# Two-layer equivariant graph network with attention over groups of edges

A Trainium2 kernel in raw Bass, and a series of changes to it. Each change is traced through the code, then its result is given.

A node stage walks seven chunks of seven 128-row tiles and writes projected features to the DRAM tables `src_tab` and `dst_tab`. Layer 0 then takes the 200000 edges in 391 groups of 512; `schedule` calls every engine's `step` for each group, and `now`, `mid` and `late` select work on group g (and the loading of group g + 1), g - 1 and g - 2, with many buffers held in two slots. Within a group the sync engine loads radial and angular data, the gpsimd engine gathers node rows and forms `edge`, the tensor engine runs six `weigh` matmuls through two halves of `pW`, the vector engine multiplies them into `blocks`, and `add_block` sums the messages in PSUM. Node and edge stages of the same style follow and produce the output. Within a block, ordering between engines is by hand-placed semaphores, with wait values computed from counts such as the group, the chunk, the window and the slot's use count.

## The inputs

The reference program's inputs, by name, type and shape:

~~~text
x: float32 [6250, 160]
src: int32 [200000]
dst: int32 [200000]
edge_attr_16: float32 [200000, 16]
edge_attr_4: float32 [200000, 4]
node_vec1: float32 [6250, 1]
L0_gnn_gamma_s: float32 [64]
L0_gnn_beta_s: float32 [64]
L0_gnn_gamma_v: float32 [32]
L0_gnn_Ws_src: float32 [64, 64]
L0_gnn_Wv_src: float32 [32, 32]
L0_gnn_Ws_dst: float32 [64, 64]
L0_gnn_Wv_dst: float32 [32, 32]
L0_gnn_W_rbf: float32 [16, 224]
L0_gnn_W_alpha: float32 [96, 64]
L0_gnn_alpha_dot: float32 [1, 4, 16]
L0_gnn_Ws_val: float32 [96, 64]
L0_gnn_Wv_val: float32 [128, 32]
L0_gnn_Wg: float32 [64, 32]
L0_gnn_w2_ss: float32 [64]
L0_gnn_w2_sv: float32 [64]
L0_gnn_w2_vs: float32 [32]
L0_gnn_w2_vv0: float32 [32]
L0_gnn_w2_vv1: float32 [32]
L0_gnn_Ws_vlin: float32 [96, 64]
L0_gnn_Wv_vlin: float32 [128, 32]
L0_gnn_Wps: float32 [64, 64]
L0_gnn_Wpv: float32 [32, 32]
L1_gnn_Wfc1: float32 [16, 64]
L1_gnn_Wfc2: float32 [64, 192]
L1_gnn_Wsc0: float32 [64, 64]
L1_gnn_Wsc1: float32 [32, 32]
L1_gnn_Wl1_0: float32 [64, 64]
L1_gnn_Wl1_1: float32 [32, 32]
L1_gnn_Wl2_s: float32 [96, 64]
L1_gnn_Wl2_v: float32 [96, 32]
L1_gnn_Wa: float32 [96, 1]
~~~

## The kernel

This version passes the check below. Parts that the changes do not touch are left out, as marked.

~~~python
import math
from contextlib import ExitStack
import numpy as np
import concourse.bass as bass
from concourse import mybir
F32 = mybir.dt.float32
I32 = mybir.dt.int32
ALU = mybir.AluOpType
ACT = mybir.ActivationFunctionType
AX = mybir.AxisListType
P = 128
N_NODES, N_EDGES = 6250, 200000
CS, CV, NB, HEADS, AS, AV = 64, 32, 16, 4, 16, 8
D = CS + 3 * CV
TILES = 4
GE = TILES * P
NG = -(-N_EDGES // GE)
NG_PAD = 392
GROUP_ROWS = 98
NT = -(-N_NODES // P)
CH = 7
NCH = NT // CH
NODES_PAD = NT * P
STATE_ROWS = 50 * P
HW = 1 + AS + 3 * AV
SW = HEADS * (1 + HW)
QW = CS + 1 + 3 * CV + 1
LEAST = -1e30
EPS = 1e-5
R2, R3 = 1 / math.sqrt(2.0), 1 / math.sqrt(3.0)
MAX_W = 50 * NG_PAD
class Chain:
    def __init__(self, eng, sem, per_round):
        self.eng, self.sem, self.per, self.base, self.k = eng, sem, per_round, 0, 0
    def begin(self, round_):
        self.base, self.k = round_ * self.per, 0
    def end(self):
        assert self.k == self.per, self.k
# ... lines 39 to 42 left out
def wait_apart(eng, sem, value, tick):
    eng.wait_ge(sem, value)
    eng.sem_inc(tick, 1)
# ... lines 46 to 50 left out
def program(nc, ctx, A, out):
    def sb(name, shape, dt=F32):
        return ctx.enter_context(nc.sbuf_tensor(name, shape, dt))
    def sem(name):
        return ctx.enter_context(nc.semaphore(name))
    def dram(name, shape, dt=F32):
        return nc.dram_tensor(name, shape, dt, kind="Internal").ap()
    src_tab = dram("src_tab", (NODES_PAD, D))
    dst_tab = dram("dst_tab", (NODES_PAD, D))
    f_tab = dram("f_tab", (NODES_PAD, CS + D))
    state = dram("state", (STATE_ROWS, SW))
    sums = dram("sums", (STATE_ROWS, QW))
    group_dram = dram("group_dram", (2, NG_PAD))
    ident = sb("ident", [P, P])
    iota_row = sb("iota_row", [P, P])
    iota_col = sb("iota_col", [P, 1])
    least_bc = sb("least_bc", [P, NG_PAD])
    window_from = sb("window_from", [1, NG_PAD + 8], I32)
    least_i = sb("least_i", [1, NG_PAD], I32)
    idx_all = sb("idx_all", [P, NG_PAD, 2 * TILES], I32)
    keep = sb("keep", [P, NT, D])
    w_edge = sb("w_edge", [P, 3, P])
    w_msg = sb("w_msg", [P, 6, 256])
    w_val = sb("w_val", [P, 5, D])
    adot = sb("adot", [P, HEADS * AS])
    gam_s = sb("gam_s", [P, CS])
    bet_s = sb("bet_s", [P, CS])
    gam_v = sb("gam_v", [P, CV])
    w_n0s = sb("w_n0s", [64, 2 * CS])
    w_n0v = sb("w_n0v", [96, 6 * CV])
    w_n1s = sb("w_n1s", [64, 2 * CS])
    w_n1v = sb("w_n1v", [96, 6 * CV])
    w_out_a = sb("w_out_a", [P, D])
    w_out_b = sb("w_out_b", [CV, D])
    w_fc1 = sb("w_fc1", [NB, 64])
    w_f01 = sb("w_f01", [64, P])
    w_f3 = sb("w_f3", [64, 96])
    w_f2 = sb("w_f2", [64, 96])
    w_c1 = sb("w_c1", [P, 97])
    w_c2 = sb("w_c2", [96, 65])
    w_c3 = sb("w_c3", [96, 96])
    attr = sb("attr", [P, NT])
    psum = [ctx.enter_context(nc.psum_tensor(f"bank_pair_{i}", [P, 1024], F32)) for i in range(4)]
    def heads(ap):
        return ap.rearrange("p (h c) -> p h c", h=HEADS)
    with ExitStack() as sx:
        def tmp(name, shape, dt=F32):
            return sx.enter_context(nc.sbuf_tensor(name, shape, dt))
# ... lines 99 to 105 left out
        fac5 = tmp("fac5", [P, 5])
        dst_g = tmp("dst_g", [GROUP_ROWS, NG_PAD // GROUP_ROWS, GE], I32)
        ext_i = tmp("ext_i", [GROUP_ROWS, 2, NG_PAD // GROUP_ROWS])
        row = tmp("row", [1, 2, NG_PAD])
# ... lines 110 to 117 left out
        with nc.Block() as block:
            @block.sync
            def _(sp):
                sp.dma_start(dst_g[:], A["dst_rows"].rearrange("(c p) e -> p c e", p=GROUP_ROWS)).then_inc(s_dst, 16)
                sp.wait_ge(s_zero, 1)
                def put(to, frm):
                    sp.dma_start(to, frm).then_inc(s_load, 16)
                    n_load[0] += 16
                put(idx_all[:], A["idx"].rearrange("g p c -> p g c"))
                put(adot[:], A["alpha_dot"].partition_broadcast(P))
                put(gam_s[:], A["gamma_s"].partition_broadcast(P))
                put(bet_s[:], A["beta_s"].partition_broadcast(P))
                put(gam_v[:], A["gamma_v"].partition_broadcast(P))
                put(attr[:], A["node_attr"])
                Wr = A["W_rbf"]
                o_ss, o_sv, o_vs, o_vv0, o_vv1 = 0, CS, 2 * CS, 2 * CS + CV, 2 * CS + 2 * CV
                def edge_rows(k):
                    return slice(NB * k, NB * k + NB)
                def edge_block(b):
                    return lambda k: (slice(64 * (b % 2) + NB * k, 64 * (b % 2) + NB * k + NB), b // 2)
                first, second = edge_block(0), edge_block(1)
                put(w_edge[first(0) + (slice(0, 64),)], Wr[:, o_ss:o_ss + 64])
                put(w_edge[first(1) + (slice(64, 128),)], Wr[:, o_sv:o_sv + 64])
                put(w_edge[second(2) + (slice(0, 64),)], Wr[:, o_sv:o_sv + 64])
                put(w_edge[second(3) + (slice(64, 128),)], Wr[:, o_sv:o_sv + 64])
                for j in range(3):
                    c = (slice(32 * j, 32 * j + 32),)
                    put(w_edge[edge_block(2)(j + 1) + c], Wr[:, o_vv0:o_vv0 + 32])
                    put(w_edge[edge_block(3)(0) + c], Wr[:, o_vs:o_vs + 32])
                    put(w_edge[edge_block(4)((j + 1) % 3 + 1) + c], Wr[:, o_vv1:o_vv1 + 32])
                    put(w_edge[edge_block(5)((j + 2) % 3 + 1) + c], Wr[:, o_vv1:o_vv1 + 32])
                Wa, Ws, Wv = A["W_alpha"], A["Ws_val"], A["Wv_val"]
                put(w_msg[0:64, 0, 96:160], Ws[0:64, :])
                put(w_msg[0:64, 0, 192:256], Wa[0:64, :])
                put(w_msg[64:128, 0, 0:32], Wv[0:64, :])
                put(w_msg[0:64, 1, 32:64], Wv[0:64, :])
                put(w_msg[64:128, 1, 64:96], Wv[0:64, :])
                for j in range(3):
                    r = slice(32 * j, 32 * j + 32)
                    u, w = 32 * ((j + 2) % 3), 32 * ((j + 1) % 3)
                    put(w_msg[r, 2, 96:160], Ws[64:96, :])
                    put(w_msg[r, 2, 192:256], Wa[64:96, :])
                    put(w_msg[r, 3, r], Wv[64:96, :])
                    put(w_msg[r, 4, u:u + 32], Wv[96:128, :])
                    put(w_msg[r, 5, w:w + 32], Wv[96:128, :])
                put(val_t[:, 0:64], A["Ws_val_t"][:, 0:64])
# ... lines 164 to 178 left out
                for j in range(3):
                    r = slice(32 * j, 32 * j + 32)
                    q = slice(96 + 32 * j, 128 + 32 * j)
                    put(w_n0v[r, r], A["Wv_src"])
# ... lines 183 to 211 left out
                sp.dma_start(row[:], group_dram.rearrange("k g -> (k g)").unsqueeze(0).rearrange("o (k g) -> o k g", k=2)).then_inc(s_row, 16)
                sp.dma_start(least_bc[:], group_dram[0, :].partition_broadcast(P)).then_inc(s_meta, 16)
                sp.wait_ge(s_init, 1)
                for i in range(5):
# ... lines 216 to 221 left out
            def _(pool):
                pool.memset(ident[:], 0.0).then_inc(s_ident, 1)
                pool.iota(iota_i[:], [[1, P]], base=0, channel_multiplier=0).then_inc(s_ident, 1)
                pool.iota(iota_ci[:], [[1, 1]], base=0, channel_multiplier=1).then_inc(s_ident, 1)
                pool.wait_ge(s_ident, 3)
                pool.affine_select(out=ident[:], in_=ident[:], compare_op=ALU.not_equal, fill=1.0, base=0,
                                   pattern=[[-1, P]], channel_multiplier=1).then_inc(s_ident, 1)
                pool.tensor_copy(iota_row[:], iota_i[:]).then_inc(s_ident, 1)
                pool.tensor_copy(iota_col[:], iota_ci[:]).then_inc(s_ident, 1)
            @block.tensor
            def _(pe):
                pe.wait_ge(s_load, n_load[0])
                nc.tensor.matmul(psum[0][0:64, 0:32], val_t[:, 0:64], wg[:], start=True, stop=True)
                nc.tensor.matmul(psum[0][0:96, 512:544], val_t[:, 64:160], wg[:], start=True, stop=True).then_inc(s_gate, 1)
            @block.vector
            def _(dve):
# ... lines 238 to 290 left out
    def project_pe(pe, it, node, w_s, w_v, S):
# ... lines 292 to 298 left out
        for t in range(CH):
# ... lines 300 to 303 left out
            nc.tensor.matmul(bank[:, 512:704], S["ntv"][:, t * P:(t + 1) * P], w_v[:], start=True,
                             stop=True).then_inc(S["pj"], 1)
    def project_act(act, it, both, S):
        act.wait_ge(S["tr"], it + 1)
# ... lines 308 to 316 left out
    def chunk_rows(table, it):
        return table.rearrange("(c t p) f -> c p t f", t=CH, p=P)[bass.ds(it, 1), :, :, :].rearrange("c p t f -> (c p) t f")
    with ExitStack() as sx:
        def tmp(name, shape, dt=F32):
            return sx.enter_context(nc.sbuf_tensor(name, shape, dt))
# ... lines 322 to 328 left out
        S = {n: sem("n0_" + n) for n in ("x", "var", "std", "node", "tr", "trc", "pj", "pjc", "ch", "tick", "out")}
# ... lines 330 to 333 left out
            def _(sp):
                with sp.Fori(0, NCH) as it:
                    sp.dma_start(x_in[:], chunk_rows(A["x"], it)).then_inc(S["x"], 16)
                    sp.wait_ge(S["pjc"], it * CH + CH)
                    for k, table in enumerate((src_tab, dst_tab)):
                        sp.dma_start(chunk_rows(table, it), both[:, k, :, :]).then_inc(S["out"], 16)
                    wait_apart(sp, S["out"], it * 32 + 32, S["tick"])
# ... lines 341 to 368 left out
            def _(act):
                with act.Fori(0, NCH) as it:
                    for k in range(3):
                        act.wait_ge(S["var"], it * 3 + k + 1)
                        nc.scalar.activation(stats[:, 1, :], stats[:, 1, :], ACT.Sqrt).then_inc(S["std"], 1)
                    project_act(act, it, both, S)
            @block.tensor
            def _(pe):
                with pe.Fori(0, NCH) as it:
                    project_pe(pe, it, node, w_n0s, w_n0v, S)
# ... lines 379 to 408 left out
def schedule(step):
    def run(eng):
        step(0, 0, 0, True, False, False)
        step(1, 1, 0, True, True, False)
        with eng.Fori(1, NG // 2) as i:
            step(i * 2, 0, i, True, True, True)
            step(i * 2 + 1, 1, i, True, True, True)
        for g in range(NG // 2 * 2, NG):
            step(g, g % 2, g // 2, True, True, True)
        step(NG, NG % 2, NG // 2, False, True, True)
        step(NG + 1, (NG + 1) % 2, (NG + 1) // 2, False, False, True)
    return run
def mid_use(slot, use):
    return use if slot == 1 else use - 1
def group_of(ap, g):
    return ap[g] if isinstance(g, int) else ap[bass.ds(g, 1)].squeeze(0)
def layer0(nc, ctx, A, K):
    (ident, iota_row, iota_col, least_bc, window_from, idx_all, w_edge, w_msg, w_val, adot, psum, state,
     src_tab, dst_tab) = (K[n] for n in (
        "ident", "iota_row", "iota_col", "least_bc", "window_from", "idx_all", "w_edge", "w_msg", "w_val",
        "adot", "psum", "state", "src_tab", "dst_tab"))
    s = {n: ctx.enter_context(nc.semaphore("l0_" + n)) for n in (
        "edge0", "edge1", "wide0", "wide1", "got0", "got1", "summed", "scaled", "turned", "turned_copied",
        "logit_turned", "logit_copied", "value_turned", "weighted", "block_done", "message", "tanh", "relu",
        "gated", "gate", "logit", "logit_step", "value_block", "value", "top", "top_at_edge", "top_read", "far",
        "shifted", "expd", "value_scaled", "rescale", "factors", "window_sum", "merged", "win_step", "dst0", "dst1",
        "state_in", "state_out", "tick", "tick_v", "tick_s", "indexed", "scalars", "at_node", "first_masks",
        "dst_taken", "related", "more_at", "more_masks", "more_dst", "more_step")}
    heads = K["heads"]
    with ExitStack() as sx:
        def tmp(name, shape, dt=F32):
            return sx.enter_context(nc.sbuf_tensor(name, shape, dt))
        idx = [tmp(f"idx{i}", [P, 2 * TILES], I32) for i in range(2)]
        got_src = [tmp(f"got_src{i}", [P, TILES, D]) for i in range(2)]
        got_dst = [tmp(f"got_dst{i}", [P, TILES, D]) for i in range(2)]
        msg = [tmp(f"msg{i}", [P, TILES, CS + D]) for i in range(2)]
        rbf4 = [tmp(f"rbf4{i}", [P, GE]) for i in range(2)]
        y16 = [tmp(f"y16{i}", [P, GE]) for i in range(2)]
        edge = [tmp(f"edge{i}", [P, GE]) for i in range(2)]
        y_all = [tmp(f"y_all{i}", [P, 4, GE]) for i in range(2)]
        y_quad = [tmp(f"y_quad{i}", [P, GE]) for i in range(2)]
        dst_bc = [tmp(f"dst_bc{i}", [P, GE], I32) for i in range(2)]
        sT2 = tmp("sT2", [P, GE])
        vT = tmp("vT", [96, GE])
        blocks = tmp("blocks", [P, 6, GE])
        th = tmp("th", [P, TILES, 96])
        rl = tmp("rl", [P, TILES, 64])
        lg = tmp("lg", [P, TILES, 64])
        gated = [tmp(f"gated{i}", [P, TILES, 256]) for i in range(2)]
        gates = tmp("gates", [P, TILES, CV])
        logits = [tmp(f"logits{i}", [P, TILES * HEADS]) for i in range(2)]
        logit_bc = [tmp(f"logit_bc{i}", [P, HEADS, GE]) for i in range(2)]
        vblocks = tmp("vblocks", [P, 5, GE])
        far = tmp("far", [P, GE])
        at_node = [tmp(f"at_node{i}", [P, GE]) for i in range(2)]
        to_node = [tmp(f"to_node{i}", [P, TILES, P]) for i in range(2)]
        M = {"at_node": at_node, "to_node": to_node, "iota_row": iota_row, "dst_more": tmp("dst_more", [P, GE], I32),
# ... lines 466 to 468 left out
             "down": tmp("down", [P, 1])}
        junk = tmp("junk", [P, HEADS, GE], mybir.dt.bfloat16)
        top = tmp("top", [P, HEADS])
        shift = tmp("shift", [P, TILES * HEADS])
# ... lines 473 to 475 left out
        diff = tmp("diff", [P, 2 * HEADS])
        fac = tmp("fac", [P, 2 * HEADS])
        part = tmp("part", [P, 2, HEADS * HW])
        pT, pW, pM, pV = psum
        messages = pM[:].rearrange("p (t c) -> p t c", t=TILES)
        def value_tile(t):
            o = 512 * (t // 2) + D * (t % 2)
            return pV[:, o:o + D]
        win = pV[:, 320:320 + HEADS * HW]
        top_edge = pV[:, 512 + 320:512 + 320 + TILES * HEADS]
        ebank = lambda b: pW[:, 512 * (b % 2):512 * (b % 2) + 512]
        with nc.Block() as block:
            @block.sync
            def _(sp):
                def load_edge(g, slot):
                    for k in range(8):
                        rows = slice(NB * k, NB * k + NB)
                        sp.dma_start(rbf4[slot][rows, :], group_of(A["rbf"], g)).then_inc(s[f"edge{slot}"], 16)
                        sp.dma_start(y16[slot][rows, :], group_of(A["y"], g)[k % 4, :].partition_broadcast(NB)).then_inc(s[f"edge{slot}"], 16)
                def load_dst(g, slot):
                    sp.dma_start(dst_bc[slot][:], group_of(A["dst_rows"], g).partition_broadcast(P)).then_inc(s[f"dst{slot}"], 16)
                def load_more_dst(g, w):
                    wait_apart(sp, s["more_at"], w, s["tick_s"])
                    sp.dma_start(M["dst_more"][:], group_of(A["dst_rows"], g).partition_broadcast(P)).then_inc(s["more_dst"], 16)
                def step(g, slot, use, now, mid, late):
                    if now:
                        if not mid:
                            load_edge(0, 0)
                            load_dst(0, 0)
                        else:
                            wait_apart(sp, s["scaled"], g, s["tick_s"])
                        load_edge(g + 1, 1 - slot)
                        if mid:
                            wait_apart(sp, s["at_node"], g, s["tick_s"])
                        load_dst(g + 1, 1 - slot)
                        if late:
                            wait_apart(sp, s["value_block"], g * 5 - 5, s["tick_s"])
                        y = group_of(A["y"], g)
                        sp.dma_start(y_all[slot][:], y.partition_broadcast(P)).then_inc(s[f"wide{slot}"], 16)
                        for k in range(4):
                            sp.dma_start(y_quad[slot][32 * k:32 * k + 32, :], y[k, :].partition_broadcast(32)).then_inc(s[f"wide{slot}"], 16)
                    window_rows(nc, sp, g, mid, late, window_from, K["least_i"], state, st_in, st_out, s,
                                load_more_dst)
                sp.sem_inc(s["state_out"], 16)
                schedule(step)(sp)
                total = sp.value_load(window_from[0:1, NG:NG + 1], min_val=1, max_val=MAX_W)
                wait_apart(sp, s["state_out"], total * 16 + 16, s["tick_s"])
                sp.wait_ge(s[f"dst{NG % 2}"], 16 * (NG // 2 + 1))
            @block.gpsimd
            def _(pool):
                def wait(sm, value):
                    wait_apart(pool, sm, value, s["tick"])
                def gather(g, slot, use, fresh):
                    if not fresh:
                        wait(s[f"got{slot}"], use * 128)
                    pool.tensor_copy(idx[slot][:], idx_all[:, bass.ds(g, 1), :].rearrange("p a c -> p (a c)")).then_inc(s["indexed"], 1)
                    wait(s["indexed"], g + 1)
                    if not fresh:
                        wait(s["summed"], g - 1)
                    for t in range(TILES):
                        for buf, table, c in ((got_src, src_tab, t), (got_dst, dst_tab, TILES + t)):
                            pool.indirect_dma_start(
                                out=buf[slot][:, t, :], out_offset=None, in_=table[:, :],
                                in_offset=bass.IndirectOffsetOnAxis(ap=idx[slot][:, c:c + 1], axis=0)
                            ).then_inc(s[f"got{slot}"], 16)
                def combine(g, slot, use, fresh):
                    wait(s[f"got{slot}"], use * 128 + 128)
                    if not fresh:
                        wait(s["turned"], g - 1)
                    twice = [P, TILES, 2, CS]
                    pool.tensor_tensor(msg[slot][:, :, 0:2 * CS].rearrange("p t (k c) -> p t k c", k=2),
                                       got_src[slot][:, :, 0:CS].unsqueeze(2).broadcast_to(twice),
                                       got_dst[slot][:, :, 0:CS].unsqueeze(2).broadcast_to(twice), ALU.add)
                    pool.tensor_tensor(msg[slot][:, :, 2 * CS:], got_src[slot][:, :, CS:D], got_dst[slot][:, :, CS:D],
                                       ALU.add).then_inc(s["summed"], 1)
                    wait(s[f"edge{slot}"], use * 256 + 256)
                    if not fresh:
                        wait(s["weighted"], g * 6 - 6)
                    pool.tensor_tensor(edge[slot][:], rbf4[slot][:], y16[slot][:], ALU.mult).then_inc(s["scaled"], 1)
                def step(g, slot, use, now, mid, late):
                    if now:
                        gather(g + 1, 1 - slot, mid_use(slot, use) + 1 if mid else 0, not mid)
                    if late:
                        more_masks(pool, wait, g - 2, K, s, M, slot, A["dst_rows"])
                    if now:
                        wait(s[f"dst{slot}"], use * 16 + 16)
                        first_masks(pool, wait, g, K, s, M, slot, late, dst_bc[slot])
                        combine(g + 1, 1 - slot, mid_use(slot, use) + 1 if mid else 0, not mid)
                pool.sem_inc(s["window_sum"], 1)
                pool.sem_inc(s["more_step"], 1)
                gather(0, 0, 0, True)
                combine(0, 0, 0, True)
                schedule(step)(pool)
            @block.tensor
            def _(pe):
                def spread_logits(p, slot, h):
                    for t in range(TILES):
                        c = t * HEADS + h
                        last = nc.tensor.transpose(ebank(h)[:, P * t:P * t + P],
                                                   logits[slot][:, c:c + 1].broadcast_to([P, P]), ident[:])
                    last.then_inc(s["logit_turned"], 1)
                def top_to_edges(slot):
                    for t in range(TILES):
                        last = nc.tensor.matmul(top_edge[:, HEADS * t:HEADS * t + HEADS], at_node[slot][:, P * t:P * t + P],
                                                top[:], start=True, stop=True)
                    last.then_inc(s["top_at_edge"], 1)
                def sum_window(w, slot):
# ... lines 583 to 589 left out
                def step(g, slot, use, now, mid, late):
# ... lines 591 to 619 left out
                        for t in range(TILES):
                            nc.tensor.transpose(pT[:, P * t:P * t + P], gated[other][:, t, 0:P], ident[:])
                            last = nc.tensor.transpose(pT[:, 512 + P * t:640 + P * t], gated[other][:, t, P:2 * P], ident[:])
                        last.then_inc(s["value_turned"], 1)
                        for h in (2, 3):
                            pe.wait_ge(s["logit_copied"], g * 4 - 4 + h - 1)
                            spread_logits(g - 1, other, h)
                    if now:
                        def weigh(b):
                            m = P if b < 2 else 96
                            if b == 0:
                                pe.wait_ge(s["scaled"], g + 1)
                            if b < 2 and mid:
                                pe.wait_ge(s["logit_copied"], g * 4 - 1 + b)
                            if b >= 2:
                                pe.wait_ge(s["block_done"], g * 6 + b // 2 * 2)
                            r = slice(64 * (b % 2), 64 * (b % 2) + 64)
                            nc.tensor.matmul(ebank(b)[0:m, :], w_edge[r, b // 2, 0:m], edge[slot][r, :], start=True,
                                             stop=True).then_inc(s["weighted"], 1)
                        def add_block(t, b):
                            c0, c1 = ((0, 256), (32, 96), (96, 256), (0, 96), (0, 96), (0, 96))[b]
                            m = P if b < 2 else 96
                            return nc.tensor.matmul(messages[:, t, c0:c1], blocks[0:m, b, P * t:P * t + P],
                                                    w_msg[0:m, b, c0:c1], start=b == 0, stop=b == 5)
                        weigh(0)
                        weigh(1)
                        for b in range(0, 6, 2):
                            if b < 4:
                                weigh(b + 2)
                                weigh(b + 3)
                            pe.wait_ge(s["block_done"], g * 6 + b + 2)
                            for t in (0, 2):
                                add_block(t, b)
                                add_block(t, b + 1)
                        for t in (1, 3):
                            for b in range(6):
                                last = add_block(t, b)
                        last.then_inc(s["message"], 1)
                    if mid:
                        pe.wait_ge(s["first_masks"], g)
                        pe.wait_ge(s["top"], first + 2)
                        top_to_edges(other)
                        pe.wait_ge(s["value_block"], g * 5)
                        for t in range(TILES):
                            if t == 2:
                                pe.wait_ge(s["top_read"], first + 1)
                            for b in range(5):
                                last = nc.tensor.matmul(value_tile(t), vblocks[:, b, P * t:P * t + P], w_val[:, b, :],
                                                        start=b == 0, stop=b == 4)
# ... lines 669 to 671 left out
            def _(act):
# ... lines 673 to 675 left out
                def exponentials(w):
# ... lines 677 to 680 left out
                    nc.scalar.activation(fac[:], diff[:], ACT.Exp).then_inc(s["factors"], 1)
                def step(g, slot, use, now, mid, late):
                    other = 1 - slot
                    if now:
                        act.wait_ge(s["turned"], g + 1)
                        if mid:
                            act.wait_ge(s["block_done"], g * 6)
                        nc.scalar.activation(sT2[:], pT[:, 0:512], ACT.Copy)
                        nc.scalar.activation(vT[:], pT[0:96, 512:1024], ACT.Copy).then_inc(s["turned_copied"], 1)
                    if mid:
                        for h in range(HEADS):
                            act.wait_ge(s["logit_turned"], g * 4 - 4 + h + 1)
                            nc.scalar.activation(logit_bc[other][:, h, :], ebank(h), ACT.Copy).then_inc(s["logit_copied"], 1)
                    if late:
                        first = first_window(act, window_from, g - 2)
# ... lines 696 to 718 left out
            def _(dve):
# ... lines 720 to 742 left out
                def merge(w):
# ... lines 744 to 750 left out
                    dve.tensor_tensor(st_out[:, HEADS:SW], part[:, 0, :], part[:, 1, :], ALU.add).then_inc(s["merged"], 1)
                def step(g, slot, use, now, mid, late):
                    other = 1 - slot
                    if late:
# ... lines 755 to 768 left out
                    if mid:
                        dve.wait_ge(s[f"wide{other}"], mid_use(slot, use) * 80 + 80)
                        dve.wait_ge(s["value_turned"], g)
                        for k in range(4):
# ... lines 773 to 775 left out
                    if now:
                        for b in range(6):
# ... lines 778 to 783 left out
                            dve.tensor_tensor(blocks[0:m, b, :], ebank(b)[0:m, :], (sT2 if b < 2 else vT)[0:m, :],
                                              ALU.mult).then_inc(s["block_done"], 1)
                    if mid:
                        first = first_window(dve, window_from, g - 1)
# ... lines 788 to 888 left out
def node1(nc, ctx, A, K):
    keep, ident, psum, state, attr = (K[n] for n in ("keep", "ident", "psum", "state", "attr"))
    chunk_rows, normalize, project_pe, project_act = (K[n] for n in ("chunk_rows", "normalize", "project_pe", "project_act"))
    with ExitStack() as sx:
        def tmp(name, shape, dt=F32):
            return sx.enter_context(nc.sbuf_tensor(name, shape, dt))
# ... lines 895 to 907 left out
        S = {n: ctx.enter_context(nc.semaphore("n1_" + n)) for n in (
# ... lines 909 to 911 left out
        with nc.Block() as block:
            @block.sync
            def _(sp):
                with sp.Fori(0, NCH) as it:
                    sp.dma_start(st[:], chunk_rows(state[0:NODES_PAD, :], it)).then_inc(S["x"], 16)
                    sp.wait_ge(S["f"], it + 1)
                    sp.dma_start(chunk_rows(K["f_tab"], it), f_out[:]).then_inc(S["out"], 16)
                    wait_apart(sp, S["out"], it * 16 + 16, S["tick"])
# ... lines 920 to 956 left out
            def _(act):
                with act.Fori(0, NCH) as it:
                    act.wait_ge(S["at"], it + 1)
                    nc.scalar.activation(agg_ta[:], psum[0][:, 0:CH * P], ACT.Copy)
                    nc.scalar.activation(agg_tb[:], psum[1][0:CV, 0:CH * P], ACT.Copy).then_inc(S["atc"], 1)
                    for t in range(CH):
                        act.wait_ge(S["res"], it * CH + t + 1)
                        nc.scalar.activation(res[:, t, :], psum[2 + t % 2][:, 0:D], ACT.Copy).then_inc(S["resc"], 1)
                    act.wait_ge(S["var"], it + 1)
                    nc.scalar.activation(stats[:, 1, :], stats[:, 1, :], ACT.Sqrt).then_inc(S["std"], 1)
                    project_act(act, it, both, S)
            @block.tensor
            def _(pe):
                with pe.Fori(0, NCH) as it:
                    pe.wait_ge(S["agg"], it + 1)
                    for t in range(CH):
                        c = slice(t * P, (t + 1) * P)
                        nc.tensor.transpose(psum[0][:, c], agg[:, t, 0:P], ident[:])
                        last = nc.tensor.transpose(psum[1][0:CV, c], agg[:, t, P:D], ident[:])
                    last.then_inc(S["at"], 1)
                    pe.wait_ge(S["atc"], it + 1)
                    for t in range(CH):
                        c = slice(t * P, (t + 1) * P)
                        if t >= 2:
                            pe.wait_ge(S["resc"], it * CH + t - 1)
                        nc.tensor.matmul(psum[2 + t % 2][:, 0:D], agg_ta[:, c], K["w_out_a"][:], start=True, stop=False)
                        nc.tensor.matmul(psum[2 + t % 2][:, 0:D], agg_tb[:, c], K["w_out_b"][:], start=False,
                                         stop=True).then_inc(S["res"], 1)
                    project_pe(pe, it, node, K["w_n1s"], K["w_n1v"], S)
def layer1(nc, ctx, A, K):
    ident, idx_all, window_from, psum, sums, f_tab = (K[n] for n in ("ident", "idx_all", "window_from", "psum", "sums", "f_tab"))
    s = {n: ctx.enter_context(nc.semaphore("l1_" + n)) for n in (
# ... lines 989 to 992 left out
    with ExitStack() as sx:
        def tmp(name, shape, dt=F32):
            return sx.enter_context(nc.sbuf_tensor(name, shape, dt))
# ... lines 996 to 1009 left out
        M = {"to_node": to_node, "iota_row": K["iota_row"], "dst_f": tmp("dst_f1", [P, TILES]),
# ... lines 1011 to 1015 left out
        def edge_tile(t, c0, c1):
            o = 512 * (t // 2) + 193 * (t % 2)
            return pE[:, o + c0:o + c1]
        by_tile = pE[:].rearrange("p (b c) -> p b c", b=2)[:, :, 0:386].rearrange("p b (t c) -> p b t c", t=2)
        with nc.Block() as block:
            @block.sync
            def _(sp):
                def load_rbf(g, slot):
                    sp.dma_start(rbf[slot][:], group_of(A["rbf"], g)).then_inc(s[f"edge{slot}"], 16)
                def step(g, slot, use, now, mid, late):
                    if now:
                        if not mid:
                            load_rbf(0, 0)
                        else:
                            wait_apart(sp, s["hidden_raw"], g, s["tick_s"])
                        load_rbf(g + 1, 1 - slot)
                        if late:
                            wait_apart(sp, s["edge_value"], g - 1, s["tick_s"])
                        e, y = s[f"wide{slot}"], group_of(A["y"], g)
                        sp.dma_start(y_scal[slot][0:64, :], y[0, :].partition_broadcast(64)).then_inc(e, 16)
                        for x in range(3):
                            sp.dma_start(y_vec[slot][32 * x:32 * x + 32, :], y[x + 1, :].partition_broadcast(32)).then_inc(e, 16)
                        sp.dma_start(y_edge[slot][:], group_of(A["y_edge"], g)).then_inc(e, 16)
                    window_rows(nc, sp, g, mid, late, window_from, K["least_i"], sums, st_in, st_out, s)
                sp.sem_inc(s["state_out"], 16)
                schedule(step)(sp)
                total = sp.value_load(window_from[0:1, NG:NG + 1], min_val=1, max_val=MAX_W)
                wait_apart(sp, s["state_out"], total * 16 + 16, s["tick_s"])
                sp.wait_ge(s[f"edge{NG % 2}"], 16 * (NG // 2 + 1))
            @block.gpsimd
            def _(pool):
                def wait(sm, value):
                    wait_apart(pool, sm, value, s["tick"])
                def gather(g, slot, use, fresh):
                    if not fresh:
                        wait(s[f"got{slot}"], use * 64)
                    pool.tensor_copy(idx[slot][:], idx_all[:, bass.ds(g, 1), 0:TILES].rearrange("p a c -> p (a c)")).then_inc(s["indexed"], 1)
                    wait(s["indexed"], g + 1)
                    if not fresh:
                        wait(s["turned"], g - 1)
                    for t in range(TILES):
                        pool.indirect_dma_start(
                            out=got[slot][:, t, :], out_offset=None, in_=f_tab[:, :],
                            in_offset=bass.IndirectOffsetOnAxis(ap=idx[slot][:, t:t + 1], axis=0)
                        ).then_inc(s[f"got{slot}"], 16)
                def step(g, slot, use, now, mid, late):
                    if now:
                        gather(g + 1, 1 - slot, mid_use(slot, use) + 1 if mid else 0, not mid)
                    if late:
                        more_masks(pool, wait, g - 2, K, s, M, slot, None)
                    if mid:
                        first_masks(pool, wait, g - 1, K, s, M, 1 - slot, late, None)
                pool.sem_inc(s["window_sum"], 1)
                pool.sem_inc(s["more_step"], 1)
                gather(0, 0, 0, True)
                schedule(step)(pool)
                pool.wait_ge(s[f"got{NG % 2}"], 64 * (NG // 2 + 1))
            @block.tensor
            def _(pe):
                def sum_window(w, slot):
# ... lines 1076 to 1079 left out
                    last.then_inc(s["window_sum"], 1)
                def step(g, slot, use, now, mid, late):
                    other = 1 - slot
                    if late:
                        first = first_window(pe, window_from, g - 2)
                        end = first_window(pe, window_from, g - 1)
                    if mid:
                        pe.wait_ge(s["hidden"], g)
                        nc.tensor.matmul(pW[:, 512:1024], K["w_f01"][:], hid[other][:], start=True, stop=True).then_inc(s["weight"], 1)
                    if now:
                        pe.wait_ge(s[f"edge{slot}"], use * 16 + 16)
                        nc.tensor.matmul(raw, K["w_fc1"][:], rbf[slot][:], start=True, stop=True).then_inc(s["hidden_raw"], 1)
                        pe.wait_ge(s[f"got{slot}"], use * 64 + 64)
                        if mid:
                            pe.wait_ge(s["turned_copied"], g)
# ... lines 1095 to 1098 left out
                    if mid:
                        nc.tensor.matmul(pW[0:96, 0:512], K["w_f3"][:], hid[other][:], start=True, stop=True).then_inc(s["weight"], 1)
                        pe.wait_ge(s["product"], g * 3 - 2)
                        nc.tensor.matmul(pW[0:96, 512:1024], K["w_f2"][:], hid[other][:], start=True, stop=True).then_inc(s["weight"], 1)
                    if late:
                        pe.wait_ge(s["first_masks"], g - 1)
# ... lines 1105 to 1121 left out
            def _(act):
                def step(g, slot, use, now, mid, late):
                    other = 1 - slot
                    if now:
                        act.wait_ge(s["hidden_raw"], g + 1)
                        nc.scalar.activation(th[:], raw, ACT.Tanh, scale=0.125).then_inc(s["hid_tanh"], 1)
                        act.wait_ge(s["turned"], g + 1)
                        nc.scalar.activation(e0T[slot][:], pT[:, 0:512], ACT.Copy)
                        nc.scalar.activation(e1T[slot][:], pT[0:96, 512:1024], ACT.Copy).then_inc(s["turned_copied"], 1)
                    if mid:
                        act.wait_ge(s["edge_sums"], g)
                        if not late:
                            act.wait_ge(s["ones"], 2)
                        nc.scalar.activation(val[other][:, :, 0:65].rearrange("p (b t) c -> p b t c", b=2), by_tile[:, :, :, 0:65],
                                             ACT.Copy).then_inc(s["scal_copied"], 1)
                schedule(step)(act)
            @block.vector
            def _(dve):
                def merge(w):
                    dve.wait_ge(s["state_in"], w * 16 + 16)
                    dve.wait_ge(s["window_sum"], w + 2)
                    dve.tensor_tensor(st_out[:], st_in[:], win, ALU.add).then_inc(s["merged"], 1)
                def step(g, slot, use, now, mid, late):
                    other = 1 - slot
                    if mid:
# ... lines 1147 to 1152 left out
                    if mid:
                        dve.wait_ge(s["weight"], g * 3 - 1)
                        dve.tensor_tensor(prod[0:96, 1, :], pW[0:96, 0:512], e1T[other][:], ALU.mult).then_inc(s["product"], 1)
                        dve.wait_ge(s[f"wide{other}"], mid_use(slot, use) * 80 + 80)
                        dve.wait_ge(s["product"], g * 3 - 2)
                        dve.tensor_tensor(prod[:, 0, :], prod[:, 0, :], y_scal[other][:], ALU.mult).then_inc(s["scaled_product"], 1)
# ... lines 1159 to 1186 left out
def node2(nc, ctx, A, K, out):
    keep, sums, attr, chunk_rows = (K[n] for n in ("keep", "sums", "attr", "chunk_rows"))
    with ExitStack() as sx:
        def tmp(name, shape, dt=F32):
            return sx.enter_context(nc.sbuf_tensor(name, shape, dt))
        S = {n: ctx.enter_context(nc.semaphore("n2_" + n)) for n in ("x0", "x1", "ch", "res", "out0", "out1")}
# ... lines 1193 to 1199 left out
            def _(sp):
                for c in range(NCH):
                    if c >= 2:
                        sp.wait_ge(S["res"], c - 1)
                    sp.dma_start(q[c % 2][:], sum_rows[c]).then_inc(S[f"x{c % 2}"], 16)
                    if c >= 1:
                        sp.wait_ge(S["res"], c)
                        sp.dma_start(out_rows[c - 1], r[(c - 1) % 2][:]).then_inc(S[f"out{(c - 1) % 2}"], 16)
                sp.wait_ge(S["res"], NCH)
                sp.dma_start(out_rows[NCH - 1], r[(NCH - 1) % 2][:]).then_inc(S[f"out{(NCH - 1) % 2}"], 16)
                for i in range(2):
                    sp.wait_ge(S[f"out{i}"], 16 * ((NCH + 1 - i) // 2))
            @block.vector
            def _(dve):
                chain = Chain(dve, S["ch"], 6)
                for c in range(NCH):
                    chain.begin(c)
                    t = q[c % 2]
                    o = r[c % 2]
                    a = attr[:, c * CH:(c + 1) * CH]
                    k = keep[:, c * CH:(c + 1) * CH, :]
                    dve.wait_ge(S[f"x{c % 2}"], 16 * (c // 2) + 16)
                    chain.step(dve.tensor_scalar(f[:, 0, :], t[:, :, QW - 1], 1.0, None, ALU.max))
                    chain.step(dve.reciprocal(f[:, 1, :], f[:, 0, :]))
                    chain.step(dve.scalar_tensor_tensor(f[:, 2, :], f[:, 1, :], 1 / math.sqrt(96.0), a, ALU.mult, ALU.mult))
                    chain.step(dve.tensor_tensor(f[:, 3, :], f[:, 2, :], t[:, :, CS], ALU.mult))
                    chain.step(dve.tensor_tensor(f[:, 3, :], f[:, 3, :], f[:, 2, :], ALU.mult))
                    by = f[:, 3, :].unsqueeze(2)
                    dve.tensor_tensor(t[:, :, 0:CS], t[:, :, 0:CS], by.broadcast_to([P, CH, CS]), ALU.mult)
                    chain.step(dve.tensor_tensor(t[:, :, CS + 1:QW - 1], t[:, :, CS + 1:QW - 1], by.broadcast_to([P, CH, 96]), ALU.mult))
                    if c >= 2:
                        dve.wait_ge(S[f"out{c % 2}"], 16 * (c // 2))
                    dve.tensor_tensor(o[:, :, 0:CS], t[:, :, 0:CS], k[:, :, 0:CS], ALU.add)
                    for x in range(3):
                        last = dve.tensor_tensor(o[:, :, CS + x:D:3], t[:, :, CS + 1 + CV * x:CS + 1 + CV * x + CV], k[:, :, CS + x:D:3], ALU.add)
                    last.then_inc(S["res"], 1)
                    chain.end()
def kernel(**inputs):
# ... lines 1238 to 1264 left out
    ins = {n[3:]: nc.dram_tensor(n, v.shape, mybir.dt.from_np(v.dtype), kind="ExternalInput").ap() for n, v in arrays.items()}
    out = nc.dram_tensor("out", (NODES_PAD, D), F32, kind="ExternalOutput").ap()
# ... lines 1267 to 1269 left out
~~~

## The check

Each version is built for the chip and then run in the instruction-level simulator with its race detector on. The run must end, and the outputs must be finite and agree with the reference within bounds. A version can fail by a data race (a PSUM bank conflict among them), a semaphore race, a deadlock, NaN or inf, wrong values, a read of memory that it has not written, or a refusal by the build. The simulator fills memory that was never written with NaN and refuses most reads of bytes that still belong to an earlier tile.

## Change 1, to the kernel above

~~~diff
--- before.py
+++ after.py
@@ -69,7 +69,7 @@
     least_i = sb("least_i", [1, NG_PAD], I32)
     idx_all = sb("idx_all", [P, NG_PAD, 2 * TILES], I32)
     keep = sb("keep", [P, NT, D])
-    w_edge = sb("w_edge", [P, 3, P])
+    w_edge = sb("w_edge", [64, 6, P])
     w_msg = sb("w_msg", [P, 6, 256])
     w_val = sb("w_val", [P, 5, D])
     adot = sb("adot", [P, HEADS * AS])
@@ -133,19 +133,16 @@
                 o_ss, o_sv, o_vs, o_vv0, o_vv1 = 0, CS, 2 * CS, 2 * CS + CV, 2 * CS + 2 * CV
                 def edge_rows(k):
                     return slice(NB * k, NB * k + NB)
-                def edge_block(b):
-                    return lambda k: (slice(64 * (b % 2) + NB * k, 64 * (b % 2) + NB * k + NB), b // 2)
-                first, second = edge_block(0), edge_block(1)
-                put(w_edge[first(0) + (slice(0, 64),)], Wr[:, o_ss:o_ss + 64])
-                put(w_edge[first(1) + (slice(64, 128),)], Wr[:, o_sv:o_sv + 64])
-                put(w_edge[second(2) + (slice(0, 64),)], Wr[:, o_sv:o_sv + 64])
-                put(w_edge[second(3) + (slice(64, 128),)], Wr[:, o_sv:o_sv + 64])
+                put(w_edge[edge_rows(0), 0, 0:64], Wr[:, o_ss:o_ss + 64])
+                put(w_edge[edge_rows(1), 0, 64:128], Wr[:, o_sv:o_sv + 64])
+                put(w_edge[edge_rows(2), 1, 0:64], Wr[:, o_sv:o_sv + 64])
+                put(w_edge[edge_rows(3), 1, 64:128], Wr[:, o_sv:o_sv + 64])
                 for j in range(3):
-                    c = (slice(32 * j, 32 * j + 32),)
-                    put(w_edge[edge_block(2)(j + 1) + c], Wr[:, o_vv0:o_vv0 + 32])
-                    put(w_edge[edge_block(3)(0) + c], Wr[:, o_vs:o_vs + 32])
-                    put(w_edge[edge_block(4)((j + 1) % 3 + 1) + c], Wr[:, o_vv1:o_vv1 + 32])
-                    put(w_edge[edge_block(5)((j + 2) % 3 + 1) + c], Wr[:, o_vv1:o_vv1 + 32])
+                    c = slice(32 * j, 32 * j + 32)
+                    put(w_edge[edge_rows(j + 1), 2, c], Wr[:, o_vv0:o_vv0 + 32])
+                    put(w_edge[edge_rows(0), 3, c], Wr[:, o_vs:o_vs + 32])
+                    put(w_edge[edge_rows((j + 1) % 3 + 1), 4, c], Wr[:, o_vv1:o_vv1 + 32])
+                    put(w_edge[edge_rows((j + 2) % 3 + 1), 5, c], Wr[:, o_vv1:o_vv1 + 32])
                 Wa, Ws, Wv = A["W_alpha"], A["Ws_val"], A["Wv_val"]
                 put(w_msg[0:64, 0, 96:160], Ws[0:64, :])
                 put(w_msg[0:64, 0, 192:256], Wa[0:64, :])
@@ -442,9 +439,9 @@
         got_src = [tmp(f"got_src{i}", [P, TILES, D]) for i in range(2)]
         got_dst = [tmp(f"got_dst{i}", [P, TILES, D]) for i in range(2)]
         msg = [tmp(f"msg{i}", [P, TILES, CS + D]) for i in range(2)]
-        rbf4 = [tmp(f"rbf4{i}", [P, GE]) for i in range(2)]
-        y16 = [tmp(f"y16{i}", [P, GE]) for i in range(2)]
-        edge = [tmp(f"edge{i}", [P, GE]) for i in range(2)]
+        rbf4 = [tmp(f"rbf4{i}", [64, GE]) for i in range(2)]
+        y16 = [tmp(f"y16{i}", [64, GE]) for i in range(2)]
+        edge = [tmp(f"edge{i}", [64, GE]) for i in range(2)]
         y_all = [tmp(f"y_all{i}", [P, 4, GE]) for i in range(2)]
         y_quad = [tmp(f"y_quad{i}", [P, GE]) for i in range(2)]
         dst_bc = [tmp(f"dst_bc{i}", [P, GE], I32) for i in range(2)]
@@ -488,10 +485,10 @@
             @block.sync
             def _(sp):
                 def load_edge(g, slot):
-                    for k in range(8):
+                    for k in range(4):
                         rows = slice(NB * k, NB * k + NB)
                         sp.dma_start(rbf4[slot][rows, :], group_of(A["rbf"], g)).then_inc(s[f"edge{slot}"], 16)
-                        sp.dma_start(y16[slot][rows, :], group_of(A["y"], g)[k % 4, :].partition_broadcast(NB)).then_inc(s[f"edge{slot}"], 16)
+                        sp.dma_start(y16[slot][rows, :], group_of(A["y"], g)[k, :].partition_broadcast(NB)).then_inc(s[f"edge{slot}"], 16)
                 def load_dst(g, slot):
                     sp.dma_start(dst_bc[slot][:], group_of(A["dst_rows"], g).partition_broadcast(P)).then_inc(s[f"dst{slot}"], 16)
                 def load_more_dst(g, w):
@@ -548,7 +545,7 @@
                                        got_dst[slot][:, :, 0:CS].unsqueeze(2).broadcast_to(twice), ALU.add)
                     pool.tensor_tensor(msg[slot][:, :, 2 * CS:], got_src[slot][:, :, CS:D], got_dst[slot][:, :, CS:D],
                                        ALU.add).then_inc(s["summed"], 1)
-                    wait(s[f"edge{slot}"], use * 256 + 256)
+                    wait(s[f"edge{slot}"], use * 128 + 128)
                     if not fresh:
                         wait(s["weighted"], g * 6 - 6)
                     pool.tensor_tensor(edge[slot][:], rbf4[slot][:], y16[slot][:], ALU.mult).then_inc(s["scaled"], 1)
@@ -632,9 +629,8 @@
                             if b < 2 and mid:
                                 pe.wait_ge(s["logit_copied"], g * 4 - 1 + b)
                             if b >= 2:
-                                pe.wait_ge(s["block_done"], g * 6 + b // 2 * 2)
-                            r = slice(64 * (b % 2), 64 * (b % 2) + 64)
-                            nc.tensor.matmul(ebank(b)[0:m, :], w_edge[r, b // 2, 0:m], edge[slot][r, :], start=True,
+                                pe.wait_ge(s["block_done"], g * 6 + b - 1)
+                            nc.tensor.matmul(ebank(b)[0:m, :], w_edge[:, b, 0:m], edge[slot][:], start=True,
                                              stop=True).then_inc(s["weighted"], 1)
                         def add_block(t, b):
                             c0, c1 = ((0, 256), (32, 96), (96, 256), (0, 96), (0, 96), (0, 96))[b]
~~~

The change stores the six `w_edge` blocks and the edge buffers on 64 partitions, loads four row sets instead of eight, and alters two wait values. Two things are to be checked: whether `edge{slot}` reaches 128 per use exactly when all of `load_edge`'s transfers have landed, and whether `block_done` at `g * 6 + b - 1` means the previous contents of `ebank(b)` have been read.

`load_edge` now makes 4 passes of two transfers at 16 each, which is 128 per use, and `combine` waits for `use * 128 + 128`. The sync engine issues `load_edge(g + 1, 1 - slot)` after `scaled` reaches g, which means that `combine(g - 1)`, the slot's previous user, has finished its wait and its multiply. One use's transfers are therefore in flight per semaphore, and the value is met only when all eight have landed. They cover rows 0 to 63, the whole of the [64, GE] buffers. Block b of `w_edge` holds the weights of row set k on rows 16k to 16k + 15 of slab b, matching the rows of `edge[slot]`, so each product sums the same terms.

`ebank(b)` alternates by `b % 2`, so its earlier content in the group is block b - 2. The vector engine runs `for b in range(6)` and increments `block_done` with each multiply, so `g * 6 + b - 1` covers blocks 0 to b - 2. The wait closes no circle: `weigh(3)` needs block 1, `weigh(4)` block 2 and `weigh(5)` block 3, and each comes from a matmul already issued.

Verdict: it passes the check.

Result: the version passed the check.

## Change 2, to the kernel above

~~~diff
--- before.py
+++ after.py
@@ -643,14 +643,12 @@
                                                     w_msg[0:m, b, c0:c1], start=b == 0, stop=b == 5)
                         weigh(0)
                         weigh(1)
-                        for b in range(0, 6, 2):
+                        for b in range(6):
                             if b < 4:
                                 weigh(b + 2)
-                                weigh(b + 3)
-                            pe.wait_ge(s["block_done"], g * 6 + b + 2)
+                            pe.wait_ge(s["block_done"], g * 6 + b + 1)
                             for t in (0, 2):
                                 add_block(t, b)
-                                add_block(t, b + 1)
                         for t in (1, 3):
                             for b in range(6):
                                 last = add_block(t, b)
~~~

The change runs the loop over message blocks one block at a time, with at most one `weigh`, one `block_done` wait and one `add_block` for each of tiles 0 and 2 in each pass. Two things are to be checked: whether `block_done` at `g * 6 + b + 1` means `blocks[:, b, :]` is written before `add_block` reads it, and whether each `weigh` overwrites `ebank(b)` only after its previous block has been read.

The vector engine writes `blocks[0:m, b, :]` in the order `for b in range(6)` and each write ends in `.then_inc(s["block_done"], 1)`. A count of `g * 6 + b + 1` therefore covers blocks 0 to b of this group, which is what `add_block(t, b)` reads. Tiles 1 and 3 run after the last pass, at `g * 6 + 6`. Tiles 0 and 2 accumulate in different banks of `pM`, and tile 1 opens its group only after tile 0 has its sixth block, so the bank-wide clearing by `start` described in the Trainium skill, page "PSUM — Partial Sum Buffer", meets no open sum.

`weigh(b)` keeps its wait for `g * 6 + b // 2 * 2`. For b = 2 and 3 that is blocks 0 and 1, for b = 4 and 5 blocks 2 and 3, so block b - 2 has been read from `ebank(b)`. The matmuls are still issued in the order 0 to 5, so `weighted` counts them as it did. `weigh(4)`, in the third pass, needs blocks 2 and 3, whose matmuls were issued in the first two passes, so no wait depends on a later instruction.

Verdict: it passes the check.

Result: the version passed the check.

## Change 3, to the kernel above

~~~diff
--- before.py
+++ after.py
@@ -488,10 +488,10 @@
             @block.sync
             def _(sp):
                 def load_edge(g, slot):
-                    for k in range(8):
+                    for k in range(4):
                         rows = slice(NB * k, NB * k + NB)
                         sp.dma_start(rbf4[slot][rows, :], group_of(A["rbf"], g)).then_inc(s[f"edge{slot}"], 16)
-                        sp.dma_start(y16[slot][rows, :], group_of(A["y"], g)[k % 4, :].partition_broadcast(NB)).then_inc(s[f"edge{slot}"], 16)
+                        sp.dma_start(y16[slot][rows, :], group_of(A["y"], g)[k, :].partition_broadcast(NB)).then_inc(s[f"edge{slot}"], 16)
                 def load_dst(g, slot):
                     sp.dma_start(dst_bc[slot][:], group_of(A["dst_rows"], g).partition_broadcast(P)).then_inc(s[f"dst{slot}"], 16)
                 def load_more_dst(g, w):
~~~

The change makes `load_edge` fill four sets of 16 rows in `rbf4` and `y16` instead of eight, and leaves the rest as it was. Two things are to be checked: whether the transfers still raise `edge{slot}` to the `use * 256 + 256` for which `combine` waits, and whether every row that `combine` multiplies into `edge[slot]` has been loaded for that group.

`load_edge` now makes 4 passes, each with two transfers that add 16, so one use raises `edge{slot}` by 4 * 2 * 16 = 128. `combine` still waits for `use * 256 + 256`. The first call, `combine(0, 0, 0, True)`, therefore needs `edge0` at 256, and `load_edge(0, 0)` supplies 128.

The next transfers for slot 0 belong to `load_edge(2, 0)`, in the sync engine's step for group 1. In front of them stands `wait_apart(sp, s["scaled"], g, s["tick_s"])`, which needs `scaled` at 1. The only increment of `scaled` is on the multiply in `combine`, behind the wait for 256. The gpsimd engine thus waits for the sync engine, which waits for the gpsimd engine. The tensor engine stops too, because `weigh(0)` waits for `scaled` at `g + 1`.

At the second place, rows 64 to 127 of `rbf4` and `y16` are never loaded, although the multiply reads all 128 and the odd blocks take `r` from 64 on. That fault is not reached first, since the multiply never starts.

Verdict: it deadlocks.

Result: the version deadlocked.

~~~text
DeadlockException: Deadlock detected!
simulate(): machine quiescent with 44 timeline(s) still parked — deadlock:
  core 0 I-1512: parked on SemWait { wait: SyncWait { sync_type: semaphore, id: 125, ant_name: Some("l0_edge0"), wait_mode: sem_ge_imm, wait_value: Some(256), wait_reg: None }, receive_overhead_ns: 8 }
  core 0 I-2364: parked on DeviceAcquire { device: Engine { engine: PE, component: WAIT_STAGE }, role: OTHER, parts: DeviceParts { mask: 65535, mode: 0 } }
  core 0 I-2364: parked on SemWait { wait: SyncWait { sync_type: semaphore, id: 132, ant_name: Some("l0_scaled"), wait_mode: sem_ge_imm, wait_value: Some(1), wait_reg: None }, receive_overhead_ns: 29 }
  core 0 I-2365: parked on DeviceAcquire { device: Engine { engine: PE, component: WAIT_STAGE }, role: OTHER, parts: DeviceParts { mask: 65535, mode: 0 } }
[cut]
~~~
